# A scratch memset in the GpSimd causal-masking step of the decoder layer's attention stage, with a one-column SBUF tensor to hold it

A Trainium2 kernel in raw Bass, reviewed for correctness before it was run.

## The reference

~~~python
import numpy as np
import jax
import jax.numpy as jnp
def _softmax(x, axis=-1):
    return jax.nn.softmax(x, axis=axis)
def _gelu(x):
    return jax.nn.gelu(x, approximate=True)
def _silu(x):
    return jax.nn.silu(x)
def _sigmoid(x):
    return jax.nn.sigmoid(x)
def _layernorm(x, axis=-1, eps=1e-05):
    m = jnp.mean(x, axis=axis, keepdims=True)
    v = jnp.var(x, axis=axis, keepdims=True)
    return (x - m) / jnp.sqrt(v + eps)
def _scatter_add(tgt, idx, src, axis=0):
    return tgt.at[idx].add(src)
def _segment_sum(src, seg, n):
    return jax.ops.segment_sum(src, seg, n)
kernel_name = 'mk_decoder_preln_d1_seqx_r4_683c66'
def setup_inputs(seed: int=0):
    np.random.seed(seed)
    _w = jnp.asarray
    def _rec_inputs():
        import jax
        import jax.numpy as jnp
        _rk = jax.random.key(seed)
        x = 7.22e-05 + 1 * jax.random.normal(jax.random.fold_in(_rk, 1), (32, 128, 256), jnp.float32)
        _lenS = 128 - jax.random.randint(jax.random.fold_in(_rk, 7), (32,), 0, max(1, 128 // 4) + 1, jnp.int32)
        _lenS2 = 128 - jax.random.randint(jax.random.fold_in(_rk, 8), (32,), 0, max(1, 128 // 4) + 1, jnp.int32)
        _ctx_1024P = jax.random.normal(jax.random.fold_in(_rk, 11), (32, 16, 256), jnp.float32)
        _ctx_1024c = jax.random.dirichlet(jax.random.fold_in(_rk, 511), 0.3 * jnp.ones((16,), jnp.float32), (32, 128))
        _ctx_1024t = jnp.einsum('bsk,bkd->bsd', _ctx_1024c, _ctx_1024P)
        _ctx_1024t = _ctx_1024t * jax.lax.rsqrt(jnp.mean(jnp.square(_ctx_1024t)) + 1e-12) * 0.953939
        ctx_1024 = 4.13588e-05 + 0.999923 * (_ctx_1024t + 0.3 * jax.random.normal(jax.random.fold_in(_rk, 611), (32, 128, 256), jnp.float32))
        return (x, ctx_1024)
    x, ctx_1024 = _rec_inputs()
    def _L0_attn_setup():
        import jax, jax.numpy as jnp
        import numpy as np
        EPS = 1e-06
        NUM_HEADS = 16
        def _phi(x):
            return jax.nn.elu(x) + 1.0
        key = jax.random.key(seed)
        ks = jax.random.split(key, 5)
        B, S, D = (2, 512, 256)
        scale = 1.0 / np.sqrt(D)
        return {'x': jax.random.normal(ks[0], (B, S, D), dtype=jnp.float32), 'Wq': jax.random.normal(ks[1], (D, D), dtype=jnp.float32) * scale, 'bq': jnp.zeros((D,), dtype=jnp.float32), 'Wk': jax.random.normal(ks[2], (D, D), dtype=jnp.float32) * scale, 'bk': jnp.zeros((D,), dtype=jnp.float32), 'Wv': jax.random.normal(ks[3], (D, D), dtype=jnp.float32) * scale, 'bv': jnp.zeros((D,), dtype=jnp.float32), 'Wo': jax.random.normal(ks[4], (D, D), dtype=jnp.float32) * scale, 'bo': jnp.zeros((D,), dtype=jnp.float32)}
    _L0_attn_all = _L0_attn_setup()
    _L0_attn_in = {k: v for k, v in _L0_attn_all.items() if k in ('Wq', 'bq', 'Wk', 'bk', 'Wv', 'bv', 'Wo', 'bo')}
    del _L0_attn_all
    def _L0_xattn_setup():
        import jax, jax.numpy as jnp
        import numpy as np
        EMBED_DIM = 256
        NUM_HEADS = 16
        HEAD_DIM = EMBED_DIM // NUM_HEADS
        def _xavier_uniform(key, out_dim, in_dim):
            limit = jnp.sqrt(6.0 / (in_dim + out_dim)).astype(jnp.float32)
            return jax.random.uniform(key, (out_dim, in_dim), jnp.float32, -limit, limit)
        key = jax.random.key(seed)
        ks = jax.random.split(key, 6)
        B, S, D = (4, 512, EMBED_DIM)
        return {'query': jax.random.normal(ks[0], (B, S, D), jnp.float32), 'key': jax.random.normal(ks[1], (B, S, D), jnp.float32), 'value': jax.random.normal(ks[2], (B, S, D), jnp.float32), 'Wq': _xavier_uniform(ks[3], D, D), 'Wk': _xavier_uniform(ks[4], D, D), 'Wv': _xavier_uniform(ks[5], D, D)}
    _L0_xattn_all = _L0_xattn_setup()
    _L0_xattn_in = {k: v for k, v in _L0_xattn_all.items() if k in ('Wq', 'Wk', 'Wv')}
    del _L0_xattn_all
    def _L0_ffn_setup():
        import jax, jax.numpy as jnp
        import numpy as np
        D_IN, D_HID = (256, 1024)
        def _ternary(key, shape):
            return jax.random.randint(key, shape, -1, 2).astype(jnp.float32)
        def _tlin(x, w, s):
            return jnp.einsum('bsi,oi->bso', x, w) * s
        key = jax.random.key(seed)
        ks = jax.random.split(key, 12)
        inv = lambda fan: 1.0 / np.sqrt(fan).astype(np.float32)
        return {'x': jax.random.normal(ks[0], (4, 512, D_IN), dtype=jnp.float32), 'w1_w': _ternary(ks[1], (D_HID, D_IN)), 'w1_s': jax.random.uniform(ks[2], (D_HID,), dtype=jnp.float32) * inv(D_IN), 'w2_w': _ternary(ks[3], (D_HID, D_IN)), 'w2_s': jax.random.uniform(ks[4], (D_HID,), dtype=jnp.float32) * inv(D_IN), 'h1_w': _ternary(ks[5], (D_HID, D_HID)), 'h1_s': jax.random.uniform(ks[6], (D_HID,), dtype=jnp.float32) * inv(D_HID), 'h2_w': _ternary(ks[7], (D_HID, D_HID)), 'h2_s': jax.random.uniform(ks[8], (D_HID,), dtype=jnp.float32) * inv(D_HID), 'w3_w': _ternary(ks[9], (D_IN, D_HID)), 'w3_s': jax.random.uniform(ks[10], (D_IN,), dtype=jnp.float32) * inv(D_HID)}
    _L0_ffn_all = _L0_ffn_setup()
    _L0_ffn_in = {k: v for k, v in _L0_ffn_all.items() if k in ('w1_w', 'w1_s', 'w2_w', 'w2_s', 'h1_w', 'h1_s', 'h2_w', 'h2_s', 'w3_w', 'w3_s')}
    del _L0_ffn_all
    return {'x': x, 'ctx_1024': ctx_1024, 'L0_attn_Wq': _L0_attn_in['Wq'], 'L0_attn_bq': _L0_attn_in['bq'], 'L0_attn_Wk': _L0_attn_in['Wk'], 'L0_attn_bk': _L0_attn_in['bk'], 'L0_attn_Wv': _L0_attn_in['Wv'], 'L0_attn_bv': _L0_attn_in['bv'], 'L0_attn_Wo': _L0_attn_in['Wo'], 'L0_attn_bo': _L0_attn_in['bo'], 'L0_xattn_Wq': _L0_xattn_in['Wq'], 'L0_xattn_Wk': _L0_xattn_in['Wk'], 'L0_xattn_Wv': _L0_xattn_in['Wv'], 'L0_ffn_w1_w': _L0_ffn_in['w1_w'], 'L0_ffn_w1_s': _L0_ffn_in['w1_s'], 'L0_ffn_w2_w': _L0_ffn_in['w2_w'], 'L0_ffn_w2_s': _L0_ffn_in['w2_s'], 'L0_ffn_h1_w': _L0_ffn_in['h1_w'], 'L0_ffn_h1_s': _L0_ffn_in['h1_s'], 'L0_ffn_h2_w': _L0_ffn_in['h2_w'], 'L0_ffn_h2_s': _L0_ffn_in['h2_s'], 'L0_ffn_w3_w': _L0_ffn_in['w3_w'], 'L0_ffn_w3_s': _L0_ffn_in['w3_s']}
def reference(x, ctx_1024, L0_attn_Wq, L0_attn_bq, L0_attn_Wk, L0_attn_bk, L0_attn_Wv, L0_attn_bv, L0_attn_Wo, L0_attn_bo, L0_xattn_Wq, L0_xattn_Wk, L0_xattn_Wv, L0_ffn_w1_w, L0_ffn_w1_s, L0_ffn_w2_w, L0_ffn_w2_s, L0_ffn_h1_w, L0_ffn_h1_s, L0_ffn_h2_w, L0_ffn_h2_s, L0_ffn_w3_w, L0_ffn_w3_s):
    import jax
    import jax.numpy as jnp
    def _L0_attn_ref(x, Wq, bq, Wk, bk, Wv, bv, Wo, bo):
        import jax, jax.numpy as jnp
        import numpy as np
        EPS = 1e-06
        NUM_HEADS = 16
        def _phi(x):
            return jax.nn.elu(x) + 1.0
        B, S, D = x.shape
        H = NUM_HEADS
        hd = D // H
        q = (x @ Wq.T + bq).reshape(B, S, H, hd).transpose(0, 2, 1, 3)
        k = (x @ Wk.T + bk).reshape(B, S, H, hd).transpose(0, 2, 1, 3)
        v = (x @ Wv.T + bv).reshape(B, S, H, hd).transpose(0, 2, 1, 3)
        q = _phi(q)
        k = _phi(k)
        kv_cum = jnp.cumsum(k[..., :, None] * v[..., None, :], axis=2)
        k_cum = jnp.cumsum(k, axis=2)
        num = jnp.einsum('bhsd,bhsde->bhse', q, kv_cum)
        den = jnp.einsum('bhsd,bhsd->bhs', q, k_cum)
        out = num / (den[..., None] + EPS)
        out = out.transpose(0, 2, 1, 3).reshape(B, S, D)
        return out @ Wo.T + bo
    def _L0_xattn_ref(query, key, value, Wq, Wk, Wv):
        import jax, jax.numpy as jnp
        import numpy as np
        EMBED_DIM = 256
        NUM_HEADS = 16
        HEAD_DIM = EMBED_DIM // NUM_HEADS
        def _xavier_uniform(key, out_dim, in_dim):
            limit = jnp.sqrt(6.0 / (in_dim + out_dim)).astype(jnp.float32)
            return jax.random.uniform(key, (out_dim, in_dim), jnp.float32, -limit, limit)
        B, S, _ = query.shape
        H, Dh = (NUM_HEADS, HEAD_DIM)
        q = (query @ Wq.T).reshape(B, S, H, Dh).transpose(0, 2, 1, 3)
        k = (key @ Wk.T).reshape(B, S, H, Dh).transpose(0, 2, 1, 3)
        v = (value @ Wv.T).reshape(B, S, H, Dh).transpose(0, 2, 1, 3)
        scale = 1.0 / jnp.sqrt(jnp.asarray(Dh, q.dtype))
        logits = jnp.einsum('bhqd,bhkd->bhqk', q, k) * scale
        attn = jax.nn.softmax(logits, axis=-1)
        out = jnp.einsum('bhqk,bhkd->bhqd', attn, v)
        out = out.transpose(0, 2, 1, 3).reshape(B, S, H * Dh)
        return out
    def _L0_ffn_ref(x, w1_w, w1_s, w2_w, w2_s, h1_w, h1_s, h2_w, h2_s, w3_w, w3_s):
        import jax, jax.numpy as jnp
        import numpy as np
        D_IN, D_HID = (256, 1024)
        def _ternary(key, shape):
            return jax.random.randint(key, shape, -1, 2).astype(jnp.float32)
        def _tlin(x, w, s):
            return jnp.einsum('bsi,oi->bso', x, w) * s
        h = jax.nn.silu(_tlin(x, w1_w, w1_s)) * _tlin(x, w2_w, w2_s)
        h = jax.nn.gelu(_tlin(h, h1_w, h1_s), approximate=False)
        h = jax.nn.gelu(_tlin(h, h2_w, h2_s), approximate=False)
        return _tlin(h, w3_w, w3_s)
    x = x + _L0_attn_ref(_layernorm(x, axis=-1), L0_attn_Wq, L0_attn_bq, L0_attn_Wk, L0_attn_bk, L0_attn_Wv, L0_attn_bv, L0_attn_Wo, L0_attn_bo)
    x = x + _L0_xattn_ref(_layernorm(x, axis=-1), ctx_1024, ctx_1024, L0_xattn_Wq, L0_xattn_Wk, L0_xattn_Wv)
    x = x + _L0_ffn_ref(_layernorm(x, axis=-1), L0_ffn_w1_w, L0_ffn_w1_s, L0_ffn_w2_w, L0_ffn_w2_s, L0_ffn_h1_w, L0_ffn_h1_s, L0_ffn_h2_w, L0_ffn_h2_s, L0_ffn_w3_w, L0_ffn_w3_s)
    return x
_drawn_inputs = setup_inputs
def setup_inputs(seed=0):
    import zlib
    import numpy as np
    out = dict(_drawn_inputs(seed))
    spreads = {'L0_attn_bq': (0.0, 0.1),
     'L0_attn_bk': (0.0, 0.1),
     'L0_attn_bv': (0.0, 0.1),
     'L0_attn_bo': (0.0, 0.1)}
    factors = {}
    for name, (base, spread) in spreads.items():
        noise = np.random.default_rng([zlib.crc32(name.encode()), seed]).standard_normal(out[name].shape)
        drawn = base * np.exp(spread * noise) if base else spread * noise
        out[name] = jnp.asarray(drawn.astype(out[name].dtype))
    for name, factor in factors.items():
        out[name] = (out[name] * factor).astype(out[name].dtype)
    return out
~~~

## The kernel before

This version passed the check below.

Parts that the change does not touch are left out, as marked.

~~~python
import concourse.bass as bass
from concourse import mybir
from contextlib import ExitStack
def decoder_layer_program(nc, x, ctxT, wqT, wkT, wvT, woT, bq, bk, bv, bo, xqT, xkT, xvT,
                          w12, h1, h2, w3, s1, s2, sh1, sh2, s3, consts, outT):
    F32, F32R, BF16, I32 = mybir.dt.float32, mybir.dt.float32r, mybir.dt.bfloat16, mybir.dt.int32
    ALU, ACT, AX = mybir.AluOpType, mybir.ActivationFunctionType, mybir.AxisListType
    P = 128
    B, S, D = x.shape
    H, HD = 16, 16
    HID = s1.shape[0]
    C = D // P
    GB = 4
    T = GB * S
    G = B // GB
    KH = HID // P
    LN_EPS, ATT_EPS, SCALE = 1e-5, 1e-6, HD ** -0.5
    NU = 4 * GB
    x2T_d = nc.dram_tensor("x2T_scratch", [D, B * S], F32, kind="Internal").ap()
    xnT_d = nc.dram_tensor("xn3T_scratch", [D, B * S], F32, kind="Internal").ap()
    parts_d = nc.dram_tensor("parts_scratch", [4, 3, D, T], BF16, kind="Internal").ap()
    def tokens(ap, g):
        v = ap.rearrange("(c p) t -> p c t", p=P)
        if isinstance(g, int):
            return v[:, :, g * T:(g + 1) * T]
        return v[:, :, bass.ds(g * T, T)]
    outer = ExitStack()
    def sem(name):
        return outer.enter_context(nc.semaphore(name))
    with outer:
        flag = outer.enter_context(nc.sbuf_tensor("inexact_flag", [1, 1], I32))
        flag_ready = sem("flag_ready")
        stored = sem("scratch_stored")
        ctx = ExitStack()
        with ctx:
            def sb(name, shape, dt=F32):
                return ctx.enter_context(nc.sbuf_tensor(name, shape, dt))
            wq, wk, wv, wo = (sb(n, [P, C, D]) for n in ("wq", "wk", "wv", "wo"))
            xwq, xwk, xwv = (sb(n, [P, C, D]) for n in ("xwq", "xwk", "xwv"))
            NC_ = consts.shape[1]
            cst = sb("cst", [P, NC_])
            ident = cst[:, 0:128]
            causal = cst[:, 128:256]
            bqc, bkc, bq1, bk1 = (sb(n, [P, C]) for n in ("bqc", "bkc", "bq1", "bk1"))
            bvb, bob = sb("bvb", [P, D]), sb("bob", [P, D])
            identb = sb("identb", [P, P], BF16)
            unused = sb("unused", [P, 1])
            mhalf, eps = sb("mhalf", [P, 1]), sb("eps", [P, 1])
            x_in = sb("x_in", [P, GB, D])
            xn1 = sb("xn1", [P, GB, D])
            xn1T = sb("xn1T", [P, C, T])
            xb = sb("xb", [P, GB, D])
            x1 = sb("x1", [P, GB, D])
            xn2 = sb("xn2", [P, GB, D])
            xn2T = sb("xn2T", [P, C, T])
            x2 = sb("x2", [P, GB, D])
            xn3 = sb("xn3", [P, GB, D])
            x2T = sb("x2T", [P, C, T])
            xn3T = sb("xn3T", [P, C, T])
            ctxs = sb("ctxs", [P, C, T])
            stats = sb("stats", [P, 3, GB, 6])
            mv = sb("mv", [P, 3, GB, 2])
            ve = sb("ve", [P, 3, GB])
            rstd = sb("rstd", [P, 3, GB])
            ex = sb("ex", [P, 2, T])
            qf = sb("qf", [P, C, T])
            kf = sb("kf", [P, C, T])
            qp = sb("qp", [P, 3, C, T], BF16)
            kp = sb("kp", [P, 3, C, T], BF16)
            Q_PARTS, K_PARTS = (0, 1, 2, 0, 1, 0), (0, 0, 0, 1, 1, 2)
            KR = HD * len(Q_PARTS)
            qs, ks = sb("qs", [KR, H, T], BF16), sb("ks", [KR, H, T], BF16)
            xqs, xks = sb("xqs", [KR + 2, H, T], BF16), sb("xks", [KR + 2, H, T], BF16)
            v = sb("v", [P, GB, H, 2 * HD])
            xv = sb("xv", [P, GB, H, 2 * HD])
            NA = 4
            att = sb("att", [P, 2, NA, 4, S])
            sums = sb("sums", [P, 2, 4, S])
            denom = sb("denom", [P, 2, H])
            rec = sb("rec", [P, 2, H])
            o = sb("o", [P, 2, D])
            oT = sb("oT", [P, 2, C, S])
            mx = sb("mx", [P, 2, H])
            nshift = sb("nshift", [P, 2, 2, H], BF16)
            shiftT = sb("shiftT", [32, 2, S], BF16)
            NX = 2 * C * P + 2 * KH * P + C * P
            wbits = sb("weight_bits", [P, NX], I32)
            NB = 4
            assert NX % NB == 0
            low = sb("low_bits", [P, NB * G + 1])
            bank = [ctx.enter_context(nc.psum_tensor(f"bank{n}", [P, 512], F32)) for n in range(8)]
            NP = 3
            pb, lin_bank, sbk, ob = bank[0:NP], bank[3], bank[4:6], bank[6:8]
            weights = sem("weights_loaded")
            const_ready = sem("const_ready")
            act_const = sem("act_const")
            x_loaded, ctx_loaded = sem("x_loaded"), sem("ctx_loaded")
            bias_ready = sem("bias_ready")
            LNS = [dict((w, sem(f"ln{n + 1}_{w}")) for w in ("stats", "mean_var", "ve", "rstd", "xn", "turned", "xnT"))
                   for n in range(3)]
            xb_done = sem("xb_done")
            qk_psum, qk_exp, qk_min, qk_done = sem("qk_psum"), sem("qk_exp"), sem("qk_min"), sem("qk_done")
            PART = {n: [sem(f"{n}_{w}") for w in ("part1", "rest", "part2", "part3", "parts_stored", "rows_loaded")]
                    for n in ("q", "k", "xq", "xk")}
            v_psum, v_done = sem("v_psum"), sem("v_done")
            lin_s, lin_c, lin_a = sem("lin_scores"), sem("lin_scores_out"), sem("lin_masked")
            av_done, sums_done, turned_sums, den_done, rec_done, divided = (
                [sem(f"{which}_{w}") for which in ("lin", "x")]
                for w in ("sums", "sums_out", "sums_turned", "denominator", "reciprocal", "divided"))
            on_turned, oT_done, wo_psum, x1_done = sem("o_turned"), sem("oT_done"), sem("wo_psum"), sem("x1_done")
            kept = sem("x1_kept")
            xq_psum, xk_psum = sem("xq_psum"), sem("xk_psum")
            xv_psum, xv_done = sem("xv_psum"), sem("xv_done")
            max_psum, max_done = sem("max_psum"), sem("max_done")
            sh_hi, sh_lo = sem("shift_hi"), sem("shift_lo")
            sh_psum, sh_done = sem("shift_turned"), sem("shift_done")
            sh_rows = [sem(f"shift_rows{n}") for n in range(2)]
            x_s, x_e = sem("x_scores"), sem("x_exp")
            x2_done = sem("x2_done")
            x2T_psum, x2T_done = sem("x2T_psum"), sem("x2T_done")
            LN1, LN2, LN3 = LNS
            wbits_loaded, wbits_read, low_done, low_psum = (
                sem(n) for n in ("wbits_loaded", "wbits_read", "low_done", "low_psum"))
            streams = {"start": "Q", "fill": "LQ", "first": "LQX", "mid": "TLQX", "drain": "TLX", "last": "TX", "end": "T"}
            plan = [("Q", "load_x", 0, dict(sync=0)), ("X", "load_bits", 0, dict(sync=0)), ("L", "load_ctx", 0, dict(sync=0)),
                    ("X", "keep_x1", 0, dict(scalar=5.1)),
                    ("Q", "q_split", 0, dict(scalar=13.6, vector=14)),
                    ("Q", "q_split2", 0, dict(scalar=14.6, gpsimd=14.8, sync=15)), ("Q", "q_rows", 0, dict(sync=16)),
                    ("Q", "k_split", 0, dict(scalar=17.6, vector=18)),
                    ("Q", "k_split2", 0, dict(scalar=18.6, gpsimd=18.8, sync=19)), ("Q", "k_rows", 0, dict(sync=19.2)),
                    ("Q", "xb", 0, dict(gpsimd=24)),
                    ("L", "xk_split2", 0, dict(scalar=23.6, gpsimd=23.8, sync=24)), ("L", "xk_rows", 0, dict(sync=26.2)),
                    ("L", "xq_split2", 0, dict(scalar=27.6, gpsimd=27.8, sync=28)), ("L", "xq_rows", 0, dict(sync=28.2))]
            for n in range(NU):
                plan += [("L", "lin_scores", n, dict(tensor=n, scalar=n + .1, gpsimd=n + .3)), ("L", "lin_sums", n, dict(tensor=n + 2)),
                         ("X", "max_scores", n, dict(tensor=n + 3.2, vector=n + 3.5)),
                         ("X", "x_scores", n, dict(tensor=n + 10.3, scalar=n + 10.4)),
                         ("X", "x_sums", n, dict(tensor=n + 12.3))]
            for b in range(GB):
                at = 4 * b
                plan += [("L", "lin_sums_out", b, dict(scalar=at + 5.6)),
                         ("L", "lin_divide", b, dict(tensor=at + 6.5, vector=at + 7.2)),
                         ("L", "lin_turn", b, dict(tensor=at + 8.3, scalar=at + 8.6)),
                         ("L", "out_project", b, dict(tensor=at + 9.3, vector=at + 10.2, gpsimd=at + 10.3)),
                         ("L", "ln2", b, dict(vector=at + 11.5)),
                         ("Q", "ln1_stats", b, dict(vector=b + 4, gpsimd=b + 4.2)), ("Q", "ln1", b, dict(vector=b + 5.5)),
                         ("X", "shift", b, dict(vector=at + 6.6, tensor=at + 7.4, scalar=at + 7.6)),
                         ("X", "x_sums_out", b, dict(scalar=at + 15.6)),
                         ("X", "x_divide", b, dict(tensor=at + 16.6, vector=at + 17.2, gpsimd=at + 17.3)),
                         ("T", "ln3", b, dict(vector=.8)) if b == 3 else ("X", "ln3", b, dict(vector=at + 18.5)),
                         ("T", "x2T", b, dict(tensor=1.6 + .7 * b, scalar=1.8 + .7 * b, sync=1.9 + .7 * b))]
            for n in range(NB):
                plan += [("X", "low_bits", n, dict(vector=21 + 1.5 * n))]
            for c in range(C):
                plan += [("Q", "ln1T", c, dict(tensor=9.6 + c, scalar=9.9 + c)),
                         ("Q", "q", c, dict(tensor=11.5 + c, scalar=12 + c, vector=12.3 + c)),
                         ("Q", "k", c, dict(tensor=15.5 + c, scalar=16 + c, vector=16.3 + c)),
                         ("Q", "v", c, dict(tensor=18.5 + c, vector=19.3 + c)),
                         ("L", "xk", c, dict(tensor=21 + c, scalar=21.6 + c, vector=22 + c)),
                         ("L", "ln2T", c, dict(tensor=24.5 + .4 * c, scalar=24.7 + .4 * c)),
                         ("L", "xq", c, dict(tensor=25.5 + c, scalar=26 + c, vector=26.4 + c)),
                         ("L", "xv", c, dict(tensor=27.5 + c, scalar=28 + c))]
            def steps(kind, engine):
                mine = [(slots[engine], step, n) for stream, step, n, slots in plan
                        if stream in streams[kind] and engine in slots]
                return [(step, n) for _, step, n in sorted(mine, key=lambda entry: entry[0])]
            def each_turn(eng, body):
                body("start", -2)
                body("fill", -1)
                body("first", 0)
                with eng.Fori(1, G - 2) as i:
                    body("mid", i)
                body("drain", G - 2)
                body("last", G - 1)
                body("end", G)
            in_banks = {"lin_divide": "sl", "lin_turn": "on", "out_project": "wo", "shift": "sh", "x_divide": "sx",
                        **{name: name for name in ("x2T", "xk", "ln1T", "q", "k", "v", "ln2T", "xq", "xv")}}
            freed = {"sx": (0, divided[1], GB), "x2T": (-1, x2T_done, 2 * C),
                     "ln1T": (2, LN1["xnT"], C), "q": (2, qk_done, 2 * C), "k": (2, qk_done, 2 * C), "v": (2, v_done, 2),
                     "ln2T": (1, LN2["xnT"], C), "xq": (1, PART["xq"][1], C), "xk": (1, PART["xk"][1], C),
                     "xv": (1, xv_done, 2), "sl": (1, divided[0], GB), "on": (1, oT_done, GB), "wo": (1, x1_done, GB),
                     "sh": (0, sh_done, GB)}
            def bank_uses(kind):
                uses = []
                for step, n in steps(kind, "tensor"):
                    if step in in_banks:
                        uses.append(f"{in_banks[step]}{n}")
                    if (step, n) == ("x2T", 3):
                        uses += [None] * PAD
                return uses
            PAD = 0
            PAD = -len(bank_uses("mid")) % NP
            lists = {kind: bank_uses(kind) for kind in streams}
            kinds = list(streams)
            before = dict(zip(kinds[1:], kinds[:-1]))
            assert lists["first"][-2 * NP:] == lists["mid"][-2 * NP:] and len(lists["mid"]) % NP == 0
            begin = {kind: sum(len(lists[k]) for k in kinds[:at]) for at, kind in enumerate(kinds)}
            def pbank(kind, use):
                return pb[(begin[kind] + lists[kind].index(use)) % NP]
            def wait_pbank(eng, kind, i, use):
                pos, turn, prev = lists[kind].index(use), i, None
                while prev is None:
                    pos -= NP
                    while pos < 0:
                        if kind == "start":
                            return
                        kind, turn = before[kind], turn - 1
                        pos += len(lists[kind])
                    prev = lists[kind][pos]
                name, n = prev[:-1], int(prev[-1])
                ahead, s, per = freed[name]
                eng.wait_ge(s, per * (turn + ahead) + (C + n if name == "k" else n) + 1)
            s_order = [step for step in steps("mid", "tensor") if step[0] in ("max_scores", "x_scores")]
            assert len(s_order) % 2 == 0
            s_freed = {"max_scores": max_done, "x_scores": x_e}
            def sbank(step, n):
                return sbk[s_order.index((step, n)) % 2]
            def wait_sbank(eng, i, step, n):
                pos = s_order.index((step, n)) - 2
                step, n = s_order[pos]
                j = i - 1 if pos < 0 else i
                if not (isinstance(j, int) and j < 0):
                    eng.wait_ge(s_freed[step], NU * j + n + 1)
            def wait_count(eng, s, count):
                if not (isinstance(count, int) and count <= 0):
                    eng.wait_ge(s, count)
            def before_in_buffer(name, g):
                last = isinstance(g, int) and g == G - 1
                return ("x" + name, g - 1) if name in "qk" else (name[1], g + 1 if last else g + 2)
            def free_rest(eng, name, g):
                prev, count = before_in_buffer(name, g)
                if not (isinstance(count, int) and count <= 0):
                    eng.wait_ge(PART[prev][3], count)
            def heads(t, first, n, width):
                return t[:, first * width:(first + n) * width].rearrange("p (h d) -> p h d", d=width)
            block = ctx.enter_context(nc.Block())
            @block.sync
            def _(eng):
                x_v = x.rearrange("(g b) s d -> g s b d", b=GB)
                def load_x(g):
                    src = x_v[g] if isinstance(g, int) else x_v[bass.ds(g, 1)].rearrange("g s b d -> (g s) b d")
                    eng.dma_start(x_in[:, :, :], src).then_inc(x_loaded, 16)
                def load_bits(g):
                    wait_count(eng, wbits_read, NB * g)
                    at = 0
                    for w in (w12.rearrange("p m z k o -> p m (z k o)"), h1.rearrange("p m k o -> p m (k o)"),
                              h2.rearrange("p m k o -> p m (k o)"),
                              w3.rearrange("p m (k2 k) o -> p (m k2) (k o)", k2=G // C)):
                        n = w.shape[2]
                        src = w[:, g, :] if isinstance(g, int) else w[:, bass.ds(g, 1), :].rearrange("p m n -> p (m n)")
                        eng.dma_start(wbits[:, at:at + n], src.bitcast(I32)).then_inc(wbits_loaded, 16)
                        at += n
                    assert at == NX
                load_x(0)
                eng.dma_start(cst[:, :], consts).then_inc(weights, 16)
                for dst, src in ((wq, wqT), (wk, wkT), (wv, wvT), (wo, woT), (xwq, xqT), (xwk, xkT), (xwv, xvT)):
                    eng.dma_start(dst[:, :, :], src.rearrange("(c p) o -> p c o", p=P)).then_inc(weights, 16)
                with nc.allow_non_contiguous_dma(reason="biases, once"):
                    eng.dma_start(bqc[:, :], bq.rearrange("(c p) -> p c", p=P)).then_inc(weights, 16)
                    eng.dma_start(bkc[:, :], bk.rearrange("(c p) -> p c", p=P)).then_inc(weights, 16)
                eng.dma_start(bvb[:, :], bv.partition_broadcast(P)).then_inc(weights, 16)
                eng.dma_start(bob[:, :], bo.partition_broadcast(P)).then_inc(weights, 16)
                eng.dma_start(ctxs[:, :, :], tokens(ctxT, 0)).then_inc(ctx_loaded, 16)
                def store_parts(name, g, parts):
                    at = ("q", "k", "xq", "xk").index(name)
                    _, _, _, part3, stored_, _ = PART[name]
                    eng.wait_ge(part3, g + 1)
                    eng.dma_start(parts_d[at].rearrange("j (c p) t -> p j c t", p=P), parts[:, :, :, :]).then_inc(stored_, 16)
                def load_rows(name, g, rows, order, last):
                    at = ("q", "k", "xq", "xk").index(name)
                    _, _, _, _, stored_, loaded = PART[name]
                    eng.wait_ge(stored_, 16 * g + 16)
                    wait_count(eng, last, NU * g)
                    for j, part in enumerate(order):
                        eng.dma_start(rows[HD * j:HD * (j + 1), :, :], parts_d[at, part].rearrange("(h d) t -> d h t", d=HD))\
                           .then_inc(loaded, 16)
                def body(kind, i):
                    for step, n in steps(kind, "sync"):
                        if step == "load_x" and kind != "start":
                            eng.wait_ge(xb_done, i + 2)
                            load_x(i + 2)
                        elif step == "load_bits":
                            load_bits(i)
                        elif step == "x2T" and n % C == C - 1:
                            eng.wait_ge(x2T_done, 2 * C * (i - 1) + n + 1)
                            dst, src = ((x2T_d, x2T), (xnT_d, xn3T))[n // C]
                            eng.dma_start(tokens(dst, i - 1), src[:, :, :]).then_inc(stored, 16)
                        elif step == "xk_split2":
                            store_parts("xk", i + 1, kp)
                        elif step == "xk_rows":
                            load_rows("xk", i + 1, xks, K_PARTS, x_s)
                        elif step == "xq_split2":
                            store_parts("xq", i + 1, qp)
                        elif step == "xq_rows":
                            load_rows("xq", i + 1, xqs, Q_PARTS, x_s)
                        elif step == "q_split2":
                            store_parts("q", i + 2, qp)
                        elif step == "q_rows":
                            load_rows("q", i + 2, qs, Q_PARTS, lin_s)
                        elif step == "k_split2":
                            store_parts("k", i + 2, kp)
                        elif step == "k_rows":
                            load_rows("k", i + 2, ks, K_PARTS, lin_s)
                        elif step == "load_ctx" and kind != "fill":
                            eng.wait_ge(xv_psum, 2 * (i + 1))
                            eng.dma_start(ctxs[:, :, :], tokens(ctxT, i + 1)).then_inc(ctx_loaded, 16)
                each_turn(eng, body)
                eng.wait_ge(stored, 32 * G)
            NW = 16 * 12
            @block.gpsimd
            def _(eng):
                eng.memset(v[:, :, :, :], 1.0).then_inc(const_ready, 1)
                eng.memset(xv[:, :, :, :], 1.0).then_inc(const_ready, 1)
                eng.memset(mhalf[:, :], -0.5).then_inc(const_ready, 1)
                eng.memset(eps[:, :], LN_EPS).then_inc(const_ready, 1)
                eng.wait_ge(const_ready, 5)
                eng.wait_ge(weights, NW)
                def ln_rstd(ln, n, g, b):
                    eng.wait_ge(ln["mean_var"], GB * g + b + 1)
                    eng.tensor_tensor(ve[:, n, b:b + 1], mv[:, n, b, 1:2], eps[:, 0:1], ALU.add).then_inc(ln["ve"], 1)
                    eng.wait_ge(ln["ve"], GB * g + b + 1)
                    eng.tensor_tensor(rstd[:, n, b:b + 1], ve[:, n, b:b + 1], mhalf[:, 0:1], ALU.pow)\
                       .then_inc(ln["rstd"], 1)
                def masked(g, n):
                    eng.wait_ge(lin_c, NU * g + n + 1)
                    slot = att[:, 0, n % NA, :, :]
                    eng.affine_select(slot, slot, [[0, 4], [1, S]], ALU.is_ge, 0.0, base=0, channel_multiplier=-1)\
                       .then_inc(lin_a, 1)
                def residual_bias(g):
                    eng.wait_ge(x_loaded, 16 * g + 16)
                    if not (isinstance(g, int) and g == 0):
                        eng.wait_ge(x1_done, GB * g)
                    eng.wait_ge(LN1["xn"], GB * g + GB)
                    eng.tensor_tensor(xb[:, :, :], x_in[:, :, :],
                                      bob[:, :].rearrange("p (o d) -> p o d", o=1).broadcast_to([P, GB, D]),
                                      ALU.add).then_inc(xb_done, 1)
                def third(name, g, rest, parts):
                    _, rested, part2, part3, stored_, _ = PART[name]
                    eng.wait_ge(part2, g + 1)
                    eng.tensor_tensor(parts[:, 2, :, :], rest[:, :, :], parts[:, 1, :, :], ALU.subtract).then_inc(part3, 1)
                def body(kind, i):
                    for step, n in steps(kind, "gpsimd"):
                        if step == "lin_scores":
                            masked(i + 1, n)
                        elif step == "ln1_stats":
                            ln_rstd(LN1, 0, i + 2, n)
                        elif step == "out_project":
                            ln_rstd(LN2, 1, i + 1, n)
                        elif step == "x_divide":
                            ln_rstd(LN3, 2, i, n)
                        elif step == "xb":
                            residual_bias(i + 2)
                        elif step == "xk_split2":
                            third("xk", i + 1, kf, kp)
                        elif step == "xq_split2":
                            third("xq", i + 1, qf, qp)
                        elif step == "q_split2":
                            third("q", i + 2, qf, qp)
                        elif step == "k_split2":
                            third("k", i + 2, kf, kp)
                each_turn(eng, body)
            @block.scalar
            def _(eng):
                eng.wait_ge(weights, NW)
                eng.preload_act_table(ACT.Exp)
                eng.activation(identb[:, :], ident, ACT.Copy).then_inc(act_const, 1)
                def turned(kind, c, g, ln, name, dst, last_use, per):
                    eng.wait_ge(ln["turned"], C * g + c + 1)
                    if c == 0:
                        wait_count(eng, last_use, per * g)
                    eng.activation(dst[:, c, :], pbank(kind, f"{name}{c}")[:, :], ACT.Copy).then_inc(ln["xnT"], 1)
                def qk_exp_(kind, g, t, c):
                    n = "qk".index(t) * C + c
                    eng.wait_ge(qk_psum, 2 * C * g + n + 1)
                    wait_count(eng, qk_done, 2 * C * g + n - 1)
                    eng.activation(ex[:, c, :], pbank(kind, f"{t}{c}")[:, :], ACT.Exp,
                                   bias=(bqc if t == "q" else bkc)[:, c:c + 1]).then_inc(qk_exp, 1)
                def scores_out(g, n):
                    eng.wait_ge(lin_s, NU * g + n + 1)
                    wait_count(eng, av_done[0], NU * g + n - NA + 1)
                    eng.activation(att[:, 0, n % NA, :, :], lin_bank[:, :].rearrange("p (j s) -> p j s", j=4), ACT.Copy)\
                       .then_inc(lin_c, 1)
                def free_parts(name, g):
                    prev, count = before_in_buffer(name, g)
                    if not (isinstance(count, int) and count <= 0):
                        eng.wait_ge(PART[prev][4], 16 * count)
                def first_part(name, g, src, parts):
                    part1, _, _, _, _, _ = PART[name]
                    eng.wait_ge(qk_done, 2 * C * g + C * "qk".index(name) + C)
                    free_parts(name, g)
                    eng.activation(parts[:, 0, :, :], src[:, :, :], ACT.Copy).then_inc(part1, 1)
                def first_part_psum(kind, name, g, ready, parts, c):
                    if c == 0:
                        free_parts(name, g)
                    eng.wait_ge(ready, C * g + c + 1)
                    eng.activation(parts[:, 0, c, :], pbank(kind, f"{name}{c}")[:, :], ACT.Copy).then_inc(PART[name][0], 1)
                def second_part(name, g, rest, parts):
                    _, rested, part2, _, _, _ = PART[name]
                    eng.wait_ge(rested, (g + 1) * (C if name[0] == "x" else 1))
                    eng.activation(parts[:, 1, :, :], rest[:, :, :], ACT.Copy).then_inc(part2, 1)
                def sums_out(g, part, b):
                    eng.wait_ge(av_done[part], NU * g + 4 * b + 4)
                    wait_count(eng, turned_sums[part], GB * g + b)
                    eng.activation(sums[:, part, :, :], ob[part][:, :].rearrange("p (u s) -> p u s", u=4), ACT.Copy)\
                       .then_inc(sums_done[part], 1)
                def oT_out(kind, i, b):
                    eng.wait_ge(on_turned, GB * i + b + 1)
                    if not (isinstance(i, int) and i == 0 and b < 2):
                        eng.wait_ge(wo_psum, GB * i + b - 1)
                    eng.activation(oT[:, b % 2, :, :], pbank(kind, f"on{b}")[:, 0:D].rearrange("p (c s) -> p c s", c=C),
                                   ACT.Copy).then_inc(oT_done, 1)
                def xv_out(kind, g, n):
                    eng.wait_ge(xv_psum, 2 * g + n + 1)
                    if n == 0:
                        wait_count(eng, av_done[1], NU * g)
                    if n == 0 and isinstance(g, int) and g == 0:
                        eng.wait_ge(const_ready, 5)
                    eng.activation(xv[:, 2 * n:2 * n + 2, :, 0:HD].rearrange("p b h d -> p (b h) d"),
                                   pbank(kind, f"xv{n}")[:, :].rearrange("p (h d) -> p h d", d=HD), ACT.Copy)\
                       .then_inc(xv_done, 1)
                def shift_out(kind, i, b):
                    eng.wait_ge(sh_psum, GB * i + b + 1)
                    wait_count(eng, sh_rows[b % 2], 32 * (2 * i + b // 2))
                    eng.activation(shiftT[:, b % 2, :],
                                   pbank(kind, f"sh{b}")[0:32, 0:S // 2].bitcast(BF16), ACT.Copy)\
                       .then_inc(sh_done, 1)
                    eng.wait_ge(sh_done, GB * i + b + 1)
                    for part in range(2):
                        eng.dma_start(xqs[KR + part:KR + part + 1, :, b * S:(b + 1) * S],
                                      shiftT[H * part:H * part + H, b % 2, :]).then_inc(sh_rows[b % 2], 16)
                def exponentials(i, n):
                    eng.wait_ge(x_s, NU * i + n + 1)
                    wait_count(eng, av_done[1], NU * i + n - NA + 1)
                    eng.activation(att[:, 1, n % NA, :, :],
                                   sbank("x_scores", n)[:, :].rearrange("p (j s) -> p j s", j=4), ACT.Exp, scale=SCALE)\
                       .then_inc(x_e, 1)
                def body(kind, i):
                    for step, n in steps(kind, "scalar"):
                        if step == "lin_scores":
                            scores_out(i + 1, n)
                        elif step == "ln1T":
                            turned(kind, n, i + 2, LN1, "ln1T", xn1T, v_psum, 2)
                        elif step == "q" or step == "k":
                            qk_exp_(kind, i + 2, step, n)
                        elif step == "q_split":
                            first_part("q", i + 2, qf, qp)
                        elif step == "k_split":
                            first_part("k", i + 2, kf, kp)
                        elif step == "q_split2":
                            second_part("q", i + 2, qf, qp)
                        elif step == "k_split2":
                            second_part("k", i + 2, kf, kp)
                        elif step == "xk":
                            first_part_psum(kind, "xk", i + 1, xk_psum, kp, n)
                        elif step == "xk_split2":
                            second_part("xk", i + 1, kf, kp)
                        elif step == "xq":
                            first_part_psum(kind, "xq", i + 1, xq_psum, qp, n)
                        elif step == "xq_split2":
                            second_part("xq", i + 1, qf, qp)
                        elif step == "xv":
                            xv_out(kind, i + 1, n)
                        elif step == "lin_sums_out":
                            sums_out(i + 1, 0, n)
                        elif step == "lin_turn":
                            oT_out(kind, i + 1, n)
# ... lines 467 to 487 left out
            def _(eng):
# ... lines 489 to 493 left out
                def mean_var(ln, n, src, g, b):
                    eng.bn_stats(stats[:, n, b, :], src[:, b, :]).then_inc(ln["stats"], 1)
                    eng.wait_ge(ln["stats"], GB * g + b + 1)
                    eng.memset(unused[0:1, :], 0.0)
                    eng.bn_aggr(mv[:, n, b, :], stats[:, n, b, :]).then_inc(ln["mean_var"], 1)
                def normalise(ln, n, dst, src, g, b, per, last):
# ... lines 500 to 770 left out
        with ctx:
            base = (nc.sbuf_base + 31) // 32 * 32
            def sb(name, shape, dt=F32):
                return ctx.enter_context(nc.sbuf_tensor(name, shape, dt))
            FA = nc.alloc_sbuf_tensor_at("general_hidden_a", [P, KH, T], F32, offset=base)
            FB = nc.alloc_sbuf_tensor_at("general_hidden_b", [P, KH, T], F32, offset=base + KH * T * 4)
            FW = nc.alloc_sbuf_tensor_at("general_weights", [P, 2, KH, P], F32, offset=base + 2 * KH * T * 4)
# ... lines 778 to 781 left out
            HA = sb("hidden_a", [P, 2, KH, T], F32R)
            HB = sb("hidden_b", [P, 2, KH, T], F32R)
# ... lines 784 to 790 left out
            bank = [ctx.enter_context(nc.psum_tensor(f"ffn_bank{n}", [P, T], F32)) for n in range(8)]
# ... lines 792 to 981 left out
            NT = KH + 2 * KH + C
# ... lines 983 to 1125 left out
_INS = ["x", "ctxT", "wqT", "wkT", "wvT", "woT", "bq", "bk", "bv", "bo", "xqT", "xkT", "xvT",
# ... lines 1127 to 1133 left out
def kernel(**inputs):
# ... lines 1135 to 1138 left out
    B, S, D = a["x"].shape
# ... lines 1140 to 1160 left out
    args = [nc.dram_tensor(f"in_{n}", arrays[n].shape, mybir.dt.from_np(arrays[n].dtype), kind="ExternalInput").ap()
            for n in _INS]
    out = nc.dram_tensor("out_T", (D, B * S), mybir.dt.float32, kind="ExternalOutput").ap()
# ... lines 1164 to 1167 left out
~~~

## The change

The linear-attention scores are copied out of PSUM by ScalarE and then masked in place by GpSimd. The change puts a small independent GpSimd instruction between the wait for the copied scores and the `affine_select` that reads them, as VectorE already does between `bn_stats` and `bn_aggr`. The instruction writes a new tensor, `idle`, that no other engine touches, so masking and its semaphore counts should stay as they were.

~~~diff
--- before.py
+++ after.py
@@ -43,9 +43,9 @@
             causal = cst[:, 128:256]
             bqc, bkc, bq1, bk1 = (sb(n, [P, C]) for n in ("bqc", "bkc", "bq1", "bk1"))
             bvb, bob = sb("bvb", [P, D]), sb("bob", [P, D])
             identb = sb("identb", [P, P], BF16)
-            unused = sb("unused", [P, 1])
+            unused, idle = sb("unused", [P, 1]), sb("idle", [P, 1])
             mhalf, eps = sb("mhalf", [P, 1]), sb("eps", [P, 1])
             x_in = sb("x_in", [P, GB, D])
             xn1 = sb("xn1", [P, GB, D])
             xn1T = sb("xn1T", [P, C, T])
@@ -322,8 +322,9 @@
                     eng.tensor_tensor(rstd[:, n, b:b + 1], ve[:, n, b:b + 1], mhalf[:, 0:1], ALU.pow)\
                        .then_inc(ln["rstd"], 1)
                 def masked(g, n):
                     eng.wait_ge(lin_c, NU * g + n + 1)
+                    eng.memset(idle[0:1, :], 0.0)
                     slot = att[:, 0, n % NA, :, :]
                     eng.affine_select(slot, slot, [[0, 4], [1, S]], ALU.is_ge, 0.0, base=0, channel_multiplier=-1)\
                        .then_inc(lin_a, 1)
                 def residual_bias(g):
~~~

## The check

The check is the build for the chip, then a run in the instruction-level simulator with its race detector on. The run must end, and the outputs must be finite and agree with the reference within bounds. The ways it can end:

A. it passes
B. a data race: two accesses to the same memory (SBUF, PSUM or DRAM) that nothing orders, a PSUM bank conflict among them
C. a semaphore race: a wait that different increments can meet, or an increment or clear that is not ordered with a wait and can change what the wait sees
D. deadlock or hang: instructions wait on each other for ever, whether the build finds the cycle, the simulator stops, or the run times out
E. NaN or inf turns up in an output or on the way
F. wrong values: finite, but they differ from the reference by more than the check allows
G. a read of memory that was never written or still holds another tile's data, or an access out of bounds
H. the build refuses the kernel: no space, an operand or instruction that the hardware rules do not allow, or a check of the builder such as low-precision accumulation
I. the chip stops the program with an error

## The review, before the run

The change adds one allocation, `idle`, of shape [128, 1] in float32. It also adds one instruction, `eng.memset(idle[0:1, :], 0.0)`, inside `masked`. The risks are the new bytes, the ordering around the new instruction, SBUF space, and addresses that move.

**Order of the scores.** ScalarE writes `att[:, 0, n % NA]` and increments `lin_c`. GpSimd executes `eng.wait_ge(lin_c, NU * g + n + 1)` before the memset, and the `affine_select` follows the memset in the same queue. A wait holds everything behind it, so moving the select one place later loses nothing. VectorE already relies on this: a wait on `ln["stats"]`, a memset of `unused`, then `bn_aggr` reading `stats`.

**Slot reuse.** `scores_out` waits for `av_done[0]` at `NU * g + n - NA + 1` before it overwrites a slot of four. The select still carries `.then_inc(lin_a, 1)`, so consumers see the masked values as before.

**Semaphore counts.** The memset carries no increment. `lin_c` and `lin_a` still rise 16 times per group (NU = 16). `const_ready` still reaches 5, because the new memset does not touch it. No new wait exists, so no new cycle can form.

**The bytes of `idle`.** The only accesses are GpSimd writes to partition 0. Nothing reads them, so stale or uninitialised reads are impossible. A separate tensor also avoids a cross-engine clash with VectorE's `unused`.

The remaining pair is memset n against memset n+1. The `lin_c` chain does not prove that memset n has finished. `scores_out(n+1)` waits for scores n+1 and for `av_done[0]` at n-2, and neither implies the select of n. Where no other GpSimd wait stands between them, consecutive writes to `idle` are therefore ordered only by the GpSimd queue.

VectorE's `unused` is slightly different. Each of its memsets follows a wait on a `bn_stats` issued after the previous memset, so that precedent does not fully cover this case.

On the machine the pair is harmless. The Trainium skill's GPSIMD Engine Reference says that consecutive Pool instructions are unordered between different Q7 cores, and that each core finishes its own share before starting the next instruction. Partition 0 always belongs to core 0, and both writes store 0.0. A race detector would have to demand a semaphore for a same-engine, same-partition write after write to object. This place deserves the least trust.

**SBUF space.** Per partition, the large items of this stage are:
- seven weights, 14336 bytes
- twelve 4 KiB activations, 49152
- `ex`/`qf`/`kf`, 12288
- `qp`/`kp`, 12288
- four row buffers, 65536
- `v`/`xv`, 16384
- `att`, 16384
- `sums`, 4096
- `o`/`oT`, 4096
- `wbits`, 2816 × 4 = 11264

With the small tensors and a 256-column `cst`, the total is about 210.8 kB. The skill's SBUF page puts the usable space at about 208 KiB, or 212992 bytes. Roughly 2 kB is left, and `idle` takes 4 bytes, or 32 if padded. A wider `consts` would narrow the margin, but its width is not visible.

**Moved addresses.** Later tensors shift by a multiple of 4 bytes, which keeps bf16 and float32 operands aligned. The second stage takes `base` from `nc.sbuf_base` after the first context has closed, so its fixed offsets do not move.

**Reuse of the address in the second stage.** Each memset is followed in the queue by a select whose `lin_a` feeds the attention sums. It is no more exposed at the block's end than `unused` is.

**Operand rules.** A GpSimd memset of a float32 SBUF tensor is already used for `eps` and `mhalf`. A single-partition memset is already used on VectorE. PSUM is not involved.

**Numerics.** No value that reaches an output is computed differently. The cost is 16 small Pool instructions per group.

Chances: A 75%, B 17%, C 1%, D 1%, E 1%, F 1%, G 1%, H 3%, I 0%.

Forecast: A.

## The result

The version failed with a data race.

~~~text
RaceCondition: Single-core race (core 0)
WRITE(idle) without proper synchronization with prior op WRITE(idle) which is Pool instruction #21, but this WRITE is only synchronized with Pool instructions through #19.
Prior Instruction I-359 :  PL Memset wait:S[lin_scores_out]>=1 out=[dt.float32@idle_set:[[1, 1], [1, 1]]] mode=Const constant=0 
Current Instruction I-362 :  PL Memset wait:S[lin_scores_out]>=2 out=[dt.float32@idle_set:[[1, 1], [1, 1]]] mode=Const constant=0 
~~~

## The repair

A later version passed the same check. Against the failing version:

~~~diff
--- before.py
+++ after.py
@@ -38,19 +38,19 @@
             wq, wk, wv, wo = (sb(n, [P, C, D]) for n in ("wq", "wk", "wv", "wo"))
             xwq, xwk, xwv = (sb(n, [P, C, D]) for n in ("xwq", "xwk", "xwv"))
             NC_ = consts.shape[1]
             cst = sb("cst", [P, NC_])
             ident = cst[:, 0:128]
             causal = cst[:, 128:256]
             bqc, bkc, bq1, bk1 = (sb(n, [P, C]) for n in ("bqc", "bkc", "bq1", "bk1"))
             bvb, bob = sb("bvb", [P, D]), sb("bob", [P, D])
             identb = sb("identb", [P, P], BF16)
-            unused, idle = sb("unused", [P, 1]), sb("idle", [P, 1])
+            unused = sb("unused", [P, 1])
             mhalf, eps = sb("mhalf", [P, 1]), sb("eps", [P, 1])
             x_in = sb("x_in", [P, GB, D])
             xn1 = sb("xn1", [P, GB, D])
             xn1T = sb("xn1T", [P, C, T])
             xb = sb("xb", [P, GB, D])
             x1 = sb("x1", [P, GB, D])
             xn2 = sb("xn2", [P, GB, D])
             xn2T = sb("xn2T", [P, C, T])
             x2 = sb("x2", [P, GB, D])
@@ -317,21 +317,20 @@
                 eng.wait_ge(weights, NW)
                 def ln_rstd(ln, n, g, b):
                     eng.wait_ge(ln["mean_var"], GB * g + b + 1)
                     eng.tensor_tensor(ve[:, n, b:b + 1], mv[:, n, b, 1:2], eps[:, 0:1], ALU.add).then_inc(ln["ve"], 1)
                     eng.wait_ge(ln["ve"], GB * g + b + 1)
                     eng.tensor_tensor(rstd[:, n, b:b + 1], ve[:, n, b:b + 1], mhalf[:, 0:1], ALU.pow)\
                        .then_inc(ln["rstd"], 1)
                 def masked(g, n):
                     eng.wait_ge(lin_c, NU * g + n + 1)
-                    eng.memset(idle[0:1, :], 0.0)
                     slot = att[:, 0, n % NA, :, :]
-                    eng.affine_select(slot, slot, [[0, 4], [1, S]], ALU.is_ge, 0.0, base=0, channel_multiplier=-1)\
+                    eng.tensor_tensor(slot, slot, causal.rearrange("p (o s) -> p o s", o=1).broadcast_to([P, 4, S]), ALU.mult)\
                        .then_inc(lin_a, 1)
                 def residual_bias(g):
                     eng.wait_ge(x_loaded, 16 * g + 16)
                     if not (isinstance(g, int) and g == 0):
                         eng.wait_ge(x1_done, GB * g)
                     eng.wait_ge(LN1["xn"], GB * g + GB)
                     eng.tensor_tensor(xb[:, :, :], x_in[:, :, :],
                                       bob[:, :].rearrange("p (o d) -> p o d", o=1).broadcast_to([P, GB, D]),
                                       ALU.add).then_inc(xb_done, 1)
~~~

## Which parts matter

Each of these was run through the same check:

- only the part of the repair at lines 326 to 328 (from `eng.memset(idle[0:1, :], 0.0)`) of the failing version: passed the check

## Why

The fault is the added line `eng.memset(idle[0:1, :], 0.0)` in `masked`. Every call writes the same element of `idle`, and the memset signals no semaphore.

The semaphore in the message, `lin_scores_out`, is `lin_c` in the code. The wait value is `NU * g + n + 1`. The value 1 is therefore g = 0, n = 0, and the value 2 is g = 0, n = 1. GpSimd calls `masked(i + 1, n)`, so both calls belong to the turn `body("fill", -1)`. The steps are sorted by slot, n + .3, so the second call comes after the first.

Between the two memsets the queue holds no wait but the second memset's own, so against the first it is ordered only by what that wait carries. `lin_c` reaches 2 when ScalarE's `scores_out(0, 1)` completes. That step waits for `lin_s` at 2. Its other wait is `wait_count(eng, av_done[0], NU * g + n - NA + 1)`, and 0 + 1 - 4 + 1 = -2, so nothing is emitted. No printed line on this path waits for the first memset, or for the `affine_select` after it, which would signal `lin_a`. The TensorE side is left out. The tool gives the sum of it: the write is synchronized with Pool through #19, while the earlier memset is #21. The two writes overlap in address and have no semaphore path between them, and the detector did not take queue order as ordering for this pair.

In later calls, from n = 4 on, the `av_done` wait reaches back to the masking of n - 4, as far as the printed lines show, and by itself does not reach the memsets of n - 1 to n - 3. Other steps can order some of those: where stream Q runs, `ln1_stats` (slots b + 4.2) puts a wait on GpSimd's own `ve` write between memset n - 1 and memset n for n = 4 to 7, and the plan sets `lin_sums` n - 2 ahead of `lin_scores` n on TensorE. The printed lines do not settle how many later pairs are unordered. Only the first pair was reported.

`unused` on VectorE looks alike but differs. The wait on `ln["stats"]` before each of its memsets is for a `bn_stats` that was queued after the previous memset.

The run of lines 326 to 328 alone passed. It removes the memset and replaces `affine_select` with a `tensor_tensor` multiply by `causal`, while `idle` stays allocated. So deleting the allocation has no part in the cure. That run does not separate the memset from the replaced select, but the kernel before the change does. It passed with the same `affine_select`, with neither the memset nor `idle`. Deleting the memset is what removes the race, and the multiply is a separate change.

This is a cure and not a silencing. The unordered pair no longer exists, and nothing is lost because no printed line reads `idle`.

If the memset had to stay, a wait on `lin_a` for the previous select should order it, for example `wait_count(eng, lin_a, NU * g + n)` ahead of the memset (not run; `wait_count` skips the count 0 of the first call). That would also make GpSimd wait for its own previous select.

The evidence does not settle which instruction is Pool #19, nor what the two numbers between I-359 and I-362 are.

## On a chip

No harm is to be expected from this pair: both writes store 0.0 to partition 0, and no printed line reads `idle`, so their order cannot change a result. The Trainium skill's GPSIMD Engine Reference adds that one Q7 core owns a given partition and finishes its share of one instruction before it starts the next. This rests on that page and the code; no chip run is shown.

## The review in hindsight

The review found the exact pair. It wrote that the `lin_c` chain "does not prove that memset n has finished" and worked out the count n-2. It also saw that `unused` differs, because a `bn_stats` wait stands between its memsets. It then chose A, with B at 17%.

The step that went wrong is "On the machine the pair is harmless", followed by "A race detector would have to demand a semaphore for a same-engine, same-partition write after write to object." Harm on the machine was put in place of the question asked, which was whether two accesses are ordered in a run with the race detector on. That the detector accepts queue order on GpSimd was assumed and not checked.

The printed code pointed the other way. In `ln_rstd`, GpSimd writes `ve` and then runs `eng.wait_ge(ln["ve"], GB * g + b + 1)` before its own next instruction reads it. VectorE does the same between `bn_stats` and `bn_aggr`. In those places the kernel does not leave a same-engine read after write to the queue, which was a reason to doubt a same-engine write after write with no wait to order it. Once the review had shown that no semaphore joined the two writes, B should have been the leading letter.

## What to carry to other kernels

When a GpSimd or VectorE instruction that runs on every trip writes a fixed scratch location, compare it with itself one trip later and name the wait or explicit drain that orders the two writes. A shared queue did not count as ordering here, even between two GpSimd memsets of the same constant to one element that nothing reads. Before copying a dummy instruction from another engine, check what orders the original with its own previous trip: for `unused` it was a wait on an instruction queued after the previous write. Keep "harmless on the chip" apart from "ordered by a semaphore", because it was the second that the race detector judged here.
